# A change to a kernel

A Trainium2 kernel in Tile. Each change is traced through the code before it is run; then its result is given, and at the end why.

## The inputs

From the reference program:

~~~python
kernel_name = 'mk_adj_preln_d2_adj_512_a450c2'
def setup_inputs(seed: int = 0):
    np.random.seed(seed)
    _w = jnp.asarray
    def _rec_inputs():
        import jax
        import jax.numpy as jnp
        _gk = jax.random.key(seed)
        x = -0.0002928 + 1 * jax.random.normal(jax.random.fold_in(_gk, 1), (128, 128, 512), jnp.float32)
        _a = jax.random.bernoulli(jax.random.fold_in(_gk, 2), 0.03125, (128, 128, 128))
        _a = jnp.logical_or(_a, jnp.swapaxes(_a, -1, -2))
        _a = jnp.logical_or(_a, jnp.eye(128, dtype=bool))
        _af = _a.astype(jnp.float32)
        _af = _af * jax.random.uniform(jax.random.fold_in(_gk, 3), (128, 128, 128), jnp.float32, 0.05, 1)
        adj = _af
        _nm = jnp.ones((128, 128), dtype=bool)
        nodemask = jnp.where(_nm, 1.0, 0.0).astype(jnp.float32)
        return x, adj, nodemask
    x, adj, nodemask = _rec_inputs()
    def _L0_gnn_setup():
        import jax, jax.numpy as jnp
        import numpy as np
        B, N, DIN, DOUT, K = (4, 2048, 512, 512, 3)
        key = jax.random.key(seed)
        ks = jax.random.split(key, 8)
        X = jax.random.normal(ks[0], (B, N, DIN), dtype=jnp.float32)
        A = jax.random.uniform(ks[1], (B, N, N), dtype=jnp.float32)
        Wv = jax.random.normal(ks[2], (DIN, DOUT), dtype=jnp.float32) * 0.02
        bv = jax.random.normal(ks[3], (DOUT,), dtype=jnp.float32) * 0.02
        aw = jax.random.normal(ks[4], (2 * DOUT, 1), dtype=jnp.float32) * 0.05
        ab = jax.random.normal(ks[5], (1,), dtype=jnp.float32) * 0.05
        Wk = jax.random.normal(ks[6], (K, DIN, DOUT), dtype=jnp.float32) * 0.02
        bk = jax.random.normal(ks[7], (K, DOUT), dtype=jnp.float32) * 0.02
        return {'X': X, 'A': A, 'Wv': Wv, 'bv': bv, 'aw': aw, 'ab': ab, 'Wk': Wk, 'bk': bk}
    _L0_gnn_all = _L0_gnn_setup()
    _L0_gnn_in = {k: v for k, v in _L0_gnn_all.items() if k in ('Wv', 'bv', 'aw', 'ab', 'Wk', 'bk', )}
    del _L0_gnn_all
    def _L1_gnn_setup():
        import jax, jax.numpy as jnp
        import numpy as np
        B, N, IN_DIM, ATT_DIM = (2, 8192, 512, 512)
        key = jax.random.key(seed)
        k1, k2, k3, k4 = jax.random.split(key, 4)
        X = jax.random.normal(k1, (B, N, IN_DIM), dtype=jnp.float32)
        adj = jax.random.uniform(k2, (B, N, N), dtype=jnp.float32)
        mask = jnp.ones((B, N), dtype=jnp.float32)
        Wqk = jax.random.normal(k3, (IN_DIM, 2 * ATT_DIM), dtype=jnp.float32) / np.sqrt(IN_DIM)
        Wv = jax.random.normal(k4, (IN_DIM, IN_DIM), dtype=jnp.float32) / np.sqrt(IN_DIM)
        return {'X': X, 'adj': adj, 'mask': mask, 'Wqk': Wqk, 'Wv': Wv}
    _L1_gnn_all = _L1_gnn_setup()
    _L1_gnn_in = {k: v for k, v in _L1_gnn_all.items() if k in ('Wqk', 'Wv', )}
    del _L1_gnn_all
    return {
        "x": x,
        "adj": adj,
        "nodemask": nodemask,
        "L0_gnn_Wv": _L0_gnn_in["Wv"],
        "L0_gnn_bv": _L0_gnn_in["bv"],
        "L0_gnn_aw": _L0_gnn_in["aw"],
        "L0_gnn_ab": _L0_gnn_in["ab"],
        "L0_gnn_Wk": _L0_gnn_in["Wk"],
        "L0_gnn_bk": _L0_gnn_in["bk"],
        "L1_gnn_Wqk": _L1_gnn_in["Wqk"],
        "L1_gnn_Wv": _L1_gnn_in["Wv"],
    }
~~~

## The kernel

This version passes the check below.

~~~python
from contextlib import ExitStack
import concourse.bass as bass
import concourse.tile as tile
from concourse import mybir
from concourse.masks import make_identity
from concourse._compat import with_exitstack
FP = mybir.dt.float32
AF = mybir.ActivationFunctionType
OP = mybir.AluOpType
AX = mybir.AxisListType
@with_exitstack
def kernel_body(
    ctx: ExitStack,
    tc: tile.TileContext,
    x: bass.AP,
    adj: bass.AP,
    nodemask: bass.AP,
    wv0: bass.AP,
    bv0: bass.AP,
    aw: bass.AP,
    ab: bass.AP,
    wk: bass.AP,
    bk: bass.AP,
    wqk: bass.AP,
    wv1: bass.AP,
    out: bass.AP,
):
    nc = tc.nc
    B, N, D = x.shape
    K = wk.shape[0]
    P = 128
    DC = D // P
    HC = DC // 2
    HD = D // 2
    G = 2
    S32 = 32
    Q = P // S32
    NP = B // G
    EPS = 1e-5
    W2 = HD + 1
    assert N == P and B <= P and B % G == 0 and D == 4 * P and K == 3
    const = ctx.enter_context(tc.tile_pool(name="const", bufs=1))
    loads = ctx.enter_context(tc.tile_pool(name="loads", bufs=3))
    front = ctx.enter_context(tc.tile_pool(name="front", bufs=2))
    small = ctx.enter_context(tc.tile_pool(name="small", bufs=3))
    psum = ctx.enter_context(tc.tile_pool(name="psum", bufs=1, space=bass.MemoryType.PSUM))
    dram = ctx.enter_context(tc.tile_pool(name="dram", bufs=3, space=bass.MemoryType.DRAM))
    setup_ctx = ExitStack()
    setup = setup_ctx.enter_context(tc.tile_pool(name="setup", bufs=1))
    late, done = {}, {}
    a1, b1, c1, e1, a2, b2, c2, e2 = (psum.tile([P, D], FP, name=n) for n in
                                      ("a1", "b1", "c1", "e1", "a2", "b2", "c2", "e2"))
    set1, set2 = (a1, b1, c1, e1), (a2, b2, c2, e2)
    def bcast(ap, offset, n):
        return bass.AP(tensor=ap.tensor, offset=ap.offset + offset, ap=[[0, P], [1, n]])
    xg, ag, agb = {}, {}, {}
    def load_x(p):
        xg[p] = loads.tile([P, G, D], FP, name="xg")
        nc.sync.dma_start(xg[p], x[p * G:(p + 1) * G].rearrange("b n d -> n b d"))
    def load_adj(p):
        s = slice(p * G, (p + 1) * G)
        ag[p] = loads.tile([P, G, N], FP, name="ag")
        nc.sync.dma_start(ag[p], adj[s].rearrange("b n m -> n b m"))
        agb[p] = loads.tile([P, G, Q, S32], FP, name="agb", bufs=2)
        v = adj[s].rearrange("g (q b) (c i) -> c b (g q) i", b=S32, i=S32)
        for c in range(Q):
            nc.gpsimd.dma_start(agb[p][c * S32:(c + 1) * S32].rearrange("p g q i -> p (g q) i"), v[c])
    nc.scalar.preload_act_table_set("natural_log_exp_and_others")
    r2 = const.tile([P, DC, 2, W2], FP, name="r2")
    t2 = const.tile([P, 4, HC, W2], FP, name="t2")
    r10 = const.tile([P, DC, 2, 2, HD], FP, name="r10")
    t10 = const.tile([P, 4, HC, 2 * HD], FP, name="t10")
    rl = const.tile([P, DC, 2, 2, HD], FP, name="rl")
    tl = const.tile([P, 4, HC, 2 * HD], FP, name="tl")
    wqk_sb = tl.rearrange("p t c o -> p (t c o)").rearrange("p (c o) -> p c o", c=DC)
    wv0_sb = t10[:, :2].rearrange("p t c o -> p (t c) o")
    wqt = setup.tile([P, DC, Q, DC, S32], FP, name="wqt")
    wkt = setup.tile([P, DC, D], FP, name="wkt")
    aw_bc = setup.tile([P, 2, D], FP, name="aw_bc")
    awr = t10[0:1, 2].rearrange("p c o -> p (c o)")
    bkr = t10[:K, 3, 0]
    nm = setup.tile([B, N], FP, name="nm")
    ab_bc = setup.tile([P, 1], FP, name="ab_bc")
    awc = setup.tile([P, 2, DC], FP, name="awc")
    bvc = setup.tile([P, DC], FP, name="bvc")
    load_x(0)
    for c in range(DC):
        nc.sync.dma_start(wqk_sb[:, c, :], wqk[c * P:(c + 1) * P])
    nc.scalar.dma_start(awr, aw.rearrange("n o -> o n"))
    nc.gpsimd.dma_start(bvc, bv0.rearrange("(p c) -> p c", c=DC))
    nc.gpsimd.dma_start(awc, aw.rearrange("(a p c) o -> p a (c o)", a=2, c=DC))
    nc.gpsimd.dma_start(ab_bc, bcast(ab, 0, 1))
    nc.gpsimd.dma_start(nm, nodemask)
    nc.gpsimd.dma_start(bkr, bk)
    ident = const.tile([P, P], FP, name="ident")
    make_identity(nc, ident)
    eps = const.tile([P, 1], FP, name="eps")
    nc.vector.memset(eps, EPS)
    ones = const.tile([P, P], FP, name="ones")
    nc.vector.memset(ones, 1.0)
    bias_a = const.tile([P, 2, HD], FP, name="bias_a")
    bias_e = const.tile([P, 2, HD], FP, name="bias_e")
    nc.gpsimd.memset(bias_a[:, 0], 0.0)
    nc.gpsimd.memset(bias_e[:, 0], 0.0)
    def rows(dst, w):
        for c in range(DC):
            nc.sync.dma_start(dst[c * S32:(c + 1) * S32],
                              w[c * P:(c + 1) * P].rearrange("(f a) o -> a f o", a=S32))
    def rows_by_halves(dst, w):
        for nh in range(2):
            rows(dst[:, :, nh], w[:, nh * HD:(nh + 1) * HD])
    rows(wv0_sb, wv0)
    rows_by_halves(r2[:, :, :, :HD], wk[2])
    load_x(1)
    for k in range(2):
        rows_by_halves(r10[:, :, :, k, :], wk[1 - k])
    def spread(dst, col):
        nc.tensor.transpose(dst, col.to_broadcast([P, P]), ident)
    def combine(r, t):
        nc.vector.tensor_sub(t[0], r[0, 1], r[0, 0])
        nc.vector.tensor_sub(t[1], r[1, 1], t[0])
        nc.vector.tensor_sub(t[2], r[1, 1], r[0, 1])
        done["right"] = nc.vector.tensor_sub(t[3], r[1, 0], t[1]).ins
        return dict(zip((5, 6, 7, 4, 1, 2, 3), t + [r[0, 0], r[1, 0], r[1, 1]]))
    def halves(r):
        blocks = {(kh, nh): r[:, kh * HC:(kh + 1) * HC, nh] for kh in range(2) for nh in range(2)}
        return {at: b.rearrange("p c k o -> p c (k o)") if len(b.shape) == 4 else b
                for at, b in blocks.items()}
    cz = const.tile([P, 1], FP, name="cz")
    maskT = const.tile([P, B], FP, name="maskT")
    wscale = const.tile([P, B], FP, name="wscale")
    def attention_columns():
        for a, bank in enumerate((b2, c2)):
            nc.tensor.matmul(bank, ones[0:1, :], awr[:, a * D:(a + 1) * D], start=True, stop=True)
            nc.scalar.copy(aw_bc[:, a, :], bank)
        for f in range(DC):
            for a in range(2):
                junk = front.tile([P, D], FP, name="junk", bufs=1)
                nc.vector.scalar_tensor_tensor(junk, wv0_sb[:, f], 1.0, aw_bc[:, a, :], op0=OP.mult,
                                               op1=OP.mult, accum_out=r2[:, f, a, HD:W2])
    def attention_constant():
        ccol = small.tile([P, 2], FP, name="ccol", bufs=1)
        for a in range(2):
            nc.vector.scalar_tensor_tensor(awc[:, a], awc[:, a], 1.0, bvc, op0=OP.mult,
                                           op1=OP.mult, accum_out=ccol[:, a:a + 1])
        for a in range(2):
            nc.tensor.matmul(e2[:, 0:1], ones, ccol[:, a:a + 1], start=(a == 0), stop=(a == 1))
        nc.vector.tensor_add(cz, e2[:, 0:1], ab_bc)
    def masks():
        nc.tensor.transpose(a2[:, :B], nm, ident[:B, :B])
        nc.scalar.copy(maskT, a2[:, :B])
        nc.scalar.activation(wscale, maskT, AF.Copy, scale=float(D) ** -0.5)
    def bias():
        nc.tensor.matmul(b2, ones[:K, :], bkr, start=True, stop=True)
        nc.scalar.copy(bias_a[:, 1], b2[:, :HD])
        nc.vector.tensor_sub(bias_e[:, 1], b2[:, HD:], bias_a[:, 1])
    def weights_transposed():
        banks = [a2, e2, a1, b1, c1, e1]
        for c in range(DC):
            for a in range(2):
                bank = banks[(c * 2 + a) % len(banks)]
                pt = bank.rearrange("p (o i) -> p o i", o=DC)
                for o in range(DC):
                    at = a * D + o * P
                    nc.tensor.transpose(pt[:, o, :], wqk_sb[:, c, at:at + P], ident)
                if a:
                    nc.scalar.copy(wkt[:, :, c * P:(c + 1) * P], pt)
                else:
                    nc.scalar.copy(wqt[:, :, :, c, :], pt.rearrange("p o (f a) -> p o f a", f=Q))
    def score_matrix(f):
        bank = set1[f]
        for o in range(DC):
            nc.tensor.matmul(bank, wqt[:, o, f].rearrange("p c a -> p (c a)"), wkt[:, o],
                             start=(o == 0), stop=(o == DC - 1))
        nc.scalar.copy(rl[:, f, :, 0, :], bank.rearrange("p (h o) -> p h o", h=2))
    def norm_relu(src, name, pool, permuted=False, bufs=1):
        mv = small.tile([P, G, 2], FP, name="mv")
        for j in range(G):
            st = small.tile([P, 6], FP, name="st")
            nc.vector.bn_stats(st, src[:, j, :])
            nc.vector.bn_aggr(mv[:, j, :], st)
        mean, var = mv[:, :, 0], mv[:, :, 1]
        r = small.tile([P, 6, G], FP, name="r")
        nc.scalar.activation(r[:, 0], var, AF.Ln, bias=eps)
        nc.scalar.activation(r[:, 1], r[:, 0], AF.Exp, scale=-0.5)
        nc.vector.tensor_mul(r[:, 2], r[:, 1], r[:, 1])
        nc.vector.scalar_tensor_tensor(r[:, 3], var, EPS, r[:, 2], op0=OP.add, op1=OP.mult)
        nc.vector.tensor_scalar(r[:, 4], r[:, 3], -0.5, 1.5, op0=OP.mult, op1=OP.add)
        rs = small.tile([P, 2, G], FP, name="rs")
        nc.vector.tensor_mul(rs[:, 0], r[:, 1], r[:, 4])
        nc.vector.scalar_tensor_tensor(rs[:, 1], mean, -1.0, rs[:, 0], op0=OP.mult, op1=OP.mult)
        h = pool.tile([P, G, D], FP, name=name, bufs=bufs)
        for j in range(G):
            to, at = h[:, j, :], src[:, j, :]
            if permuted:
                to, at = unpermuted(to), at.rearrange("p (c f a) -> p c f a", c=DC, f=Q)
            nc.scalar.activation(to, at, AF.Relu, bias=rs[:, 1, j:j + 1], scale=rs[:, 0, j:j + 1])
        return h
    def unpermuted(h):
        return h.rearrange("p (f c a) -> p c f a", c=DC, f=Q)
    wcols = [const.tile([P, S32], FP, name=f"wcol{i}") for i in range(3)]
    for t in wcols:
        nc.gpsimd.memset(t, 0.0)
    HV, LEFT, Y2, PZ, T, TT, AT, X1, H2, LEFT2 = ({} for _ in range(10))
    def by_blocks(h):
        hd = dram.tile([G, P, D], FP, name="hd")
        nc.sync.dma_start(hd.rearrange("g n d -> n g d"), h)
        hv = front.tile([P, G, Q, P], FP, name="hv")
        v = hd.rearrange("g (q b) (c i) -> c b (g q) i", b=S32, i=P)
        for c in range(DC):
            at = hv[c * S32:(c + 1) * S32].rearrange("p g q i -> p (g q) i")
            done["hv"] = nc.sync.dma_start(at, v[c]).ins
        return hv
    def transposed(hv, dst):
        for j in range(G):
            nc.vector.transpose(dst[:, j].rearrange("p f (n b) -> p f n b", n=Q),
                                hv[:, j].rearrange("p n (f a) -> p f n a", f=Q))
    def transposed_by_pe(h, dst, banks):
        for j in range(G):
            pt = banks[j].rearrange("p (f n) -> p f n", f=Q)
            for f in range(Q):
                nc.tensor.transpose(pt[:, f, :], h[:, j, f * P:(f + 1) * P], ident)
            (nc.vector.tensor_copy if j else nc.scalar.copy)(dst[:, j], pt)
    def left_sums(hT, pool, name, bufs):
        blocks = {(j, kh): hT[:, j, kh * HC:(kh + 1) * HC].rearrange("p c n -> p (c n)")
                  for j in range(G) for kh in range(2)}
        s = pool.tile([P, 4, HC * N], FP, name=name, bufs=bufs)
        nc.vector.tensor_add(s[:, 0], blocks[1, 0], blocks[1, 1])
        nc.vector.tensor_sub(s[:, 1], s[:, 0], blocks[0, 0])
        nc.vector.tensor_sub(s[:, 2], blocks[0, 0], blocks[1, 0])
        done["left"] = nc.vector.tensor_sub(s[:, 3], blocks[0, 1], s[:, 1]).ins
        return dict(zip((5, 6, 7, 3, 1, 2, 4), [s[:, i] for i in range(4)] +
                        [blocks[0, 0], blocks[0, 1], blocks[1, 1]]))
    def strassen(banks, left, right, s, first, ends, steps={}):
        w = right[1].shape[-1]
        a, b, c, e = (t[:, :w] for t in banks)
        def product(bank, i, start=False):
            for k in range(HC):
                nc.tensor.matmul(bank, left[i][:, k * P:(k + 1) * P], right[i][:, k],
                                 start=(start and k == 0), stop=(k == HC - 1),
                                 skip_group_check=True)
            if i in steps:
                steps[i]()
        product(a, 1, first)
        nc.scalar.copy(b, a)
        product(e, 5, first)
        nc.scalar.copy(s[:, 0], e)
        product(b, 6)
        nc.scalar.copy(c, b)
        product(a, 2)
        ends[0, 0](a)
        product(c, 7)
        nc.scalar.copy(s[:, 1], c)
        ends[1, 1](e, s[:, 1])
        product(b, 3)
        ends[0, 1](b, s[:, 0])
        product(c, 4)
        ends[1, 0](c)
    def norm0(p):
        h = norm_relu(xg[p], "h", front)
        HV[p] = by_blocks(h)
    def begin(p):
        hT = front.tile([P, G, DC, N], FP, name="x")
        transposed(HV.pop(p), hT)
        LEFT[p] = left_sums(hT, front, "sx", 2)
    def y2(p):
        y = Y2[p] = front.tile([P, G, 2, W2], FP, name="y2")
        s = front.tile([P, 2, W2], FP, name="s2", bufs=1)
        strassen(set2, LEFT[p], right2, s, True, {
            (0, 0): lambda a: nc.scalar.copy(y[:, 0, 0], a),
            (1, 1): lambda e, t: nc.vector.tensor_add(y[:, 1, 1], e, t),
            (0, 1): lambda b, t: nc.vector.tensor_add(y[:, 0, 1], b, t),
            (1, 0): lambda c: nc.scalar.copy(y[:, 1, 0], c)})
        if p > 1:
            t = small.tile([P, G, S32], FP, name="pzt", bufs=1)
            nc.vector.transpose(t, y[:, :, 0, W2 - S32:])
            d = dram.tile([G, Q, S32], FP, name="pzd")
            nc.gpsimd.dma_start(d.rearrange("g q b -> q g b"), t[S32 - 1::S32])
            PZ[p] = front.tile([P, G, N], FP, name="pz", bufs=1)
            nc.gpsimd.dma_start(PZ[p].rearrange("p g n -> p (g n)"), bcast(d, 0, G * N))
        else:
            PZ[p] = a2[:, :G * N].rearrange("p (g n) -> p g n", g=G)
            for j in range(G):
                spread(PZ[p][:, j, :], y[:, j, 0, HD:])
    def attention(p, room):
        a, y, pz = ag.pop(p), Y2[p], PZ.pop(p)
        z = room.rearrange("p (g n) -> p g n", g=G)
        for j in range(G):
            nc.vector.tensor_scalar(z[:, j, :], pz[:, j, :], y[:, j, 1, HD:], cz, op0=OP.add, op1=OP.add)
        nc.vector.scalar_tensor_tensor(z, z, 0.2, z, op0=OP.mult, op1=OP.max)
        nc.scalar.activation(z, z, AF.Exp)
        d = small.tile([P, 2, G], FP, name="d")
        for j in range(G):
            nc.vector.scalar_tensor_tensor(z[:, j, :], z[:, j, :], 1.0, a[:, j, :], op0=OP.mult,
                                           op1=OP.mult, accum_out=d[:, 0, j:j + 1])
        nc.vector.tensor_scalar(d[:, 0], d[:, 0], 1e-12, None, op0=OP.add)
        nc.vector.reciprocal(d[:, 1], d[:, 0])
        t = T[p] = front.tile([P, G, N], FP, name="t", bufs=1)
        for j in range(G):
            done["t"] = nc.vector.tensor_scalar(t[:, j, :], z[:, j, :], d[:, 1, j:j + 1], None,
                                                op0=OP.mult).ins
        AT[p] = front.tile([P, G, N], FP, name="aT", bufs=3)
        nc.vector.transpose(AT[p].rearrange("p g n -> p (g n)"),
                            agb.pop(p).rearrange("p g q i -> p (g q i)"))
        for j in range(G):
            b = p * G + j
            nc.scalar.activation(AT[p][:, j, :], AT[p][:, j, :], AF.Copy, scale=maskT[:, b:b + 1])
    def t_transposed(p):
        t, tt = T.pop(p), front.tile([P, G, N], FP, name="tt", bufs=1)
        pt = a2[:, :G * N].rearrange("p (g n) -> p g n", g=G)
        for j in range(G):
            nc.tensor.transpose(pt[:, j, :], t[:, j, :], ident)
        nc.scalar.copy(tt, pt)
        TT[p] = tt
    def seed():
        nc.scalar.copy(a1, bias_a.rearrange("p k o -> p (k o)"))
        nc.scalar.copy(e1, bias_e.rearrange("p k o -> p (k o)"))
    blocks1 = [(0, 0, a1), (1, 1, e1), (0, 1, b1), (1, 0, c1)]
    def behind(what, op, *args):
        with tc.issue_after(done[what]):
            return op(*args)
    def y10(p, steps):
        s = front.tile([P, 2, D], FP, name="s0", bufs=1)
        strassen(set1, LEFT.pop(p), right10, s, False, {
            (0, 0): lambda a: None,
            (1, 1): lambda e, t: behind("left" if p else "t", nc.vector.tensor_add, e, e, t),
            (0, 1): lambda b, t: behind("left" if p else "t", nc.vector.tensor_add, b, b, t),
            (1, 0): lambda c: None}, steps)
        return s
    def inner(p):
        y = Y2.pop(p)
        z = front.tile([P, G, 2, HD], FP, name="zz", bufs=1)
        for j, nh, bank in blocks1:
            nc.tensor.matmul(bank[:, :HD], TT[p][:, j, :], y[:, j, nh, :HD], start=False, stop=True,
                             skip_group_check=True)
            nc.scalar.copy(z[:, j, nh], bank[:, :HD])
        return z
    def outer(p, z):
        tt, xs = TT.pop(p), xg.pop(p)
        hb = X1[p] = front.tile([P, G, D], FP, name="x1", bufs=3)
        for j, nh, bank in blocks1:
            nc.tensor.matmul(bank[:, HD:], tt[:, j, :], z[:, j, nh], start=False, stop=True,
                             skip_group_check=True)
        for j, nh, bank in blocks1:
            at = slice(nh * HD, (nh + 1) * HD)
            behind("left", nc.vector.scalar_tensor_tensor, hb[:, j, at], bank[:, HD:], 0.0,
                   xs[:, j, at], OP.max, OP.add)
    def aggregate(p, j, bank):
        to, h2 = bank, H2[p][:, j, :]
        if p == NP - 1:
            to, h2 = bank.rearrange("p (c f a) -> p c f a", c=DC, f=Q), unpermuted(h2)
        nc.tensor.matmul(to, AT[p][:, j, :], h2, start=True, stop=True)
    def layer1(p, steps={}):
        if p + 1 < NP:
            yv = late["p"].tile([P, G, 2, 2, HD], FP, name="yv")
        else:
            yv = t10[:, :2].rearrange("p t c o -> p (t c o)").rearrange(
                "p (j h k d) -> p j h k d", j=G, h=2, k=2)
        o = {(j, nh): yv[:, j, nh].rearrange("p k d -> p (k d)") for j in range(G) for nh in range(2)}
        s = late["p"].tile([P, 2, D], FP, name="s1")
        w = wcols[p % 3]
        last = p == NP - 1
        def end12(b, t):
            nc.vector.tensor_add(o[0, 1], b, t)
            aggregate(p, 0, a2)
            if last:
                score(p, yv, w, a2, 0)
                finish_graph(p, yv, w, 0, b1)
        def end22(e, t):
            nc.vector.tensor_add(o[1, 1], e, t)
            if last:
                end(t[:, :G])
        strassen(set2, LEFT2.pop(p), rightl, s, True, {
            (0, 0): lambda a: nc.scalar.copy(o[0, 0], a),
            (1, 1): end22,
            (0, 1): end12,
            (1, 0): lambda c: nc.scalar.copy(o[1, 0], c)}, steps)
        aggregate(p, 1, e2)
        if last:
            score(p, yv, w, e2, 1)
            finish_graph(p, yv, w, 1, c1)
        else:
            score(p, yv, w, a2, 0)
            score(p, yv, w, e2, 1)
        return yv, w, s
    def finish_graph(p, yv, w, j, bank):
        pw = bank[:, :G * N].rearrange("p (g n) -> p g n", g=G)
        spread(pw[:, j, :], w[:, j:j + 1])
        finish(small.tile([P, G], FP, name="peak"), p, yv, w, pw, slice(j, j + 1))
    def score(p, yv, w, agg, j):
        junk = front.tile([P, D], FP, name="junk", bufs=1)
        b = p * G + j
        nc.vector.scalar_tensor_tensor(
            junk.rearrange("p (k d) -> p k d", k=2), agg.rearrange("p (k d) -> p k d", k=2),
            wscale[:, b:b + 1], yv[:, j, :, 0, :], op0=OP.mult, op1=OP.mult,
            accum_out=w[:, j:j + 1])
    def spread_scores(col):
        t = small.tile([P, S32], FP, name="pwt", bufs=1)
        nc.vector.transpose(t, col)
        d = dram.tile([G, Q, S32], FP, name="pwd")
        for j in range(G):
            nc.gpsimd.dma_start(d[j], t[j::S32])
        dst = front.tile([P, G, N], FP, name="pw", bufs=1)
        nc.gpsimd.dma_start(dst.rearrange("p g n -> p (g n)"), bcast(d, 0, G * N))
        return dst
    def finish(peak, p, yv, ws, pw, graphs=slice(0, G)):
        w = ws[:, :6 * G].rearrange("p (k g) -> p k g", g=G)
        js = range(G)[graphs]
        nc.vector.tensor_reduce(peak[:, graphs], pw[:, graphs, :], AX.X, OP.max, negate=True)
        for j in js:
            ej = front.tile([P, N], FP, name="ej")
            nc.scalar.activation(ej, pw[:, j, :], AF.Exp, bias=peak[:, j:j + 1],
                                 accum_out=w[:, 2, j:j + 1])
        w = w[:, :, graphs]
        nc.vector.tensor_add(w[:, 3], w[:, 0], peak[:, graphs])
        nc.scalar.activation(w[:, 4], w[:, 3], AF.Exp)
        nc.vector.reciprocal(w[:, 5], w[:, 2])
        nc.vector.tensor_mul(w[:, 3], w[:, 4], w[:, 5])
        x1 = X1[p]
        for at, j in enumerate(js):
            o = x1[:, j, :].rearrange("p (k d) -> p k d", k=2)
            nc.vector.scalar_tensor_tensor(o, yv[:, j, :, 1, :], w[:, 3, at:at + 1], o,
                                           op0=OP.mult, op1=OP.add)
        nc.sync.dma_start(out[p * G:(p + 1) * G][graphs].rearrange("b n d -> n b d"), x1[:, graphs])
    ends = []
    def end(peak):
        while ends:
            finish(peak, *ends.pop())
    h0 = norm_relu(xg[0], "h", front, True)
    weights_transposed()
    hT0 = front.tile([P, G, DC, N], FP, name="x")
    transposed_by_pe(h0, hT0, (a2, e2))
    attention_columns()
    attention_constant()
    bias()
    LEFT[0] = left_sums(hT0, front, "sx", 2)
    score_matrix(0)
    score_matrix(1)
    masks()
    right2 = combine(halves(r2), [t2[:, i] for i in range(4)])
    with tc.issue_after(done["right"]):
        norm0(1)
    right10 = combine(halves(r10), [t10[:, i] for i in range(4)])
    with tc.issue_after(done["right"]), tc.issue_after(done["hv"]):
        for p in range(2):
            load_adj(p)
        y2(0)
        attention(0, front.tile([P, D], FP, name="junk", bufs=1)[:, :G * N])
        load_x(2)
        load_adj(2)
        rows_by_halves(rl[:, :, :, 1, :], wv1)
    score_matrix(2)
    score_matrix(3)
    seed()
    for p in range(NP + 1):
        if p < NP:
            def lefts():
                if p + 1 < NP:
                    behind("t", begin, p + 1)
                if p > 0:
                    behind("left", hidden_left)
            def hidden_left():
                X2 = late["p"].tile([P, G, DC, N], FP, name="x2")
                transposed(HV2, X2)
                LEFT2[p - 1] = left_sums(X2, late["p"], "sx2", 1)
            s0 = y10(p, {1: lefts, 6: lambda: t_transposed(p)})
            end(s0[:, 0, :G])
            z = inner(p)
            if p + 1 < NP:
                y2(p + 1)
            outer(p, z)
            if p == 0:
                setup_ctx.close()
                late["p"] = ctx.enter_context(tc.tile_pool(name="late", bufs=1))
            if p + 1 < NP:
                seed()
            H2[p] = norm_relu(X1[p], "h2", late["p"], p == NP - 1)
            if p + 1 < NP:
                HV2 = by_blocks(H2[p])
            if p + 2 < NP:
                norm0(p + 2)
            if p + 3 < NP:
                load_x(p + 3)
                load_adj(p + 3)
        room = None
        if p > 0:
            def last_left():
                hT = front.tile([P, G, DC, N], FP, name="x")
                transposed_by_pe(H2[p], hT, (b1, c1))
                LEFT2[p] = left_sums(hT, front, "sx", 2)
            yv, w, s = layer1(p - 1, {3: last_left} if p == NP - 1 else {})
            if p < NP:
                ends.append((p - 1, yv, w, spread_scores(w)))
            room = s[:, 0, :G * N]
        if p + 1 < NP:
            attention(p + 1, front.tile([P, D], FP, name="junk", bufs=1)[:, :G * N]
                      if room is None else room)
        if p == 0:
            rightl = behind("t", combine, halves(rl), [tl[:, i] for i in range(4)])
_INS = ['x', 'adj', 'nodemask', 'L0_gnn_Wv', 'L0_gnn_bv', 'L0_gnn_aw', 'L0_gnn_ab', 'L0_gnn_Wk',
        'L0_gnn_bk', 'L1_gnn_Wqk', 'L1_gnn_Wv']
def kernel(**inputs):
    import numpy as _np
    import concourse.bacc as _bacc
    import concourse.tile as _tile
    from concourse import mybir as _mybir
    from concourse.bass_utils import run_bass_kernel_spmd as _run
    nc = _bacc.Bacc("TRN2", target_bir_lowering=False, num_devices=1)
    arrays, args = {}, []
    for name in _INS:
        a = _np.ascontiguousarray(inputs[name])
        arrays[f"in_{name}_dram"] = a
        args.append(nc.dram_tensor(f"in_{name}_dram", a.shape, _mybir.dt.from_np(a.dtype), kind="ExternalInput").ap())
    args.append(nc.dram_tensor("out_0_dram", inputs['x'].shape, _mybir.dt.float32, kind="ExternalOutput").ap())
    with _tile.TileContext(nc) as tc:
        kernel_body(tc, *args)
    r = _run(nc, [arrays], core_ids=[0])
    return r.results[0]["out_0_dram"]
~~~

## The check

Each version is built for the chip and then run in the instruction-level simulator with its race detector on. The run must end, and the outputs must be finite and agree with the reference within bounds. A version can fail by a data race, a semaphore race, a deadlock, NaN or inf, wrong values, a read of memory that it has not written, or a refusal by the build. The simulator fills memory that was never written with NaN and refuses most reads of bytes that still belong to an earlier tile. Tile gives a tile its slot at its first write; tiles of one tag take their slots in the order in which the code first writes them, while other ready work may be reordered; a deadlock over slots is found when the kernel is built. The race detector takes semaphore waits and drains, with what follows from them, as order. Queue order serves between TensorE's matmuls and transposes, except in the row-tile case below; on another engine it does not order a compute instruction's write after an earlier compute instruction's read, whatever the distance. It also counts as data races, when nothing orders them, two engines on one PSUM bank and 32-partition quadrant, reads included; two matmuls from different row tiles of one tiling mode into one bank and quadrant; and two Pool instructions in which different Q7 cores both read or both write the same 16 partitions, the cores being counted from each operand's start partition. A wait on an engine's compute instruction covers its earlier compute instructions. Most reads of SBUF or PSUM bytes last written under another tensor's name are refused, padding included.

## Change 1, to the kernel above

~~~diff
--- before.py
+++ after.py
@@ -194,7 +194,8 @@
             to, at = h[:, j, :], src[:, j, :]
             if permuted:
                 to, at = unpermuted(to), at.rearrange("p (c f a) -> p c f a", c=DC, f=Q)
-            nc.scalar.activation(to, at, AF.Relu, bias=rs[:, 1, j:j + 1], scale=rs[:, 0, j:j + 1])
+            done[name] = nc.scalar.activation(to, at, AF.Relu, bias=rs[:, 1, j:j + 1],
+                                              scale=rs[:, 0, j:j + 1]).ins
         return h
     def unpermuted(h):
         return h.rearrange("p (f c a) -> p c f a", c=DC, f=Q)
@@ -371,7 +372,7 @@
             if last:
                 end(t[:, :G])
         strassen(set2, LEFT2.pop(p), rightl, s, True, {
-            (0, 0): lambda a: nc.scalar.copy(o[0, 0], a),
+            (0, 0): lambda a: behind("h2", nc.scalar.copy, o[0, 0], a),
             (1, 1): end22,
             (0, 1): end12,
             (1, 0): lambda c: nc.scalar.copy(o[1, 0], c)}, steps)
@@ -459,6 +460,8 @@
                     behind("t", begin, p + 1)
                 if p > 0:
                     behind("left", hidden_left)
+                if p + 2 < NP:
+                    behind("left", norm0, p + 2)
             def hidden_left():
                 X2 = late["p"].tile([P, G, DC, N], FP, name="x2")
                 transposed(HV2, X2)
@@ -477,8 +480,6 @@
             H2[p] = norm_relu(X1[p], "h2", late["p"], p == NP - 1)
             if p + 1 < NP:
                 HV2 = by_blocks(H2[p])
-            if p + 2 < NP:
-                norm0(p + 2)
             if p + 3 < NP:
                 load_x(p + 3)
                 load_adj(p + 3)
~~~

### Trace

1. The hunks, in diff order.
 - Hunk 1: `norm_relu` stores its last Relu instruction in `done[name]`, under key "h" or "h2".
 - Hunk 2: in `layer1`, the ScalarE copy of product sum `a` (bank a2) into `o[0, 0]` is wrapped in `behind("h2", ...)`.
 - Hunk 3: `lefts` gains `behind("left", norm0, p + 2)`, guarded by p + 2 < NP. It touches tags h, hd, hv, mv, st, r, rs.
 - Hunk 4: the later `norm0(p + 2)` is removed.

2. Is `xg[p + 2]` present when the moved `norm0` runs? For p=0, `load_x(2)` precedes the loop. For p=1, `load_x(3)` comes from trip 0's `load_x(p + 3)`. A middle trip p=30 reads xg[32], loaded in trip 29. The last call is p=61 and reads xg[63], loaded in trip 60. All present.

3. Tag hv has two slots in `front`. The new order of first writes is HV[1], HV[2] (trip 0, lefts), HV2 of graph pair 0, HV[3] (trip 1, lefts), HV2 of pair 1.
 - HV[3] reuses HV[2]'s slot. `begin(2)` in trip 1 reads HV[2], and it is traced before `norm0(3)`.
 - HV2 of pair 0 reuses HV[1]'s slot, read by `begin(1)` in trip 0.
 - HV2 of pair 1 reuses HV2 of pair 0's slot, read by `hidden_left` in trip 1.
 Every reader precedes the next claimant, so the rotation closes.

4. Tag h has one slot. `norm0(2)` rewrites it after the `hd` DMA of `norm0(1)` has read it, and that DMA waits for nothing in the loop. The edge to `done["left"]` points at a subtraction traced just before: with p=0 it is set by `begin(1)`, later by `hidden_left`. `norm0` does not alter that key. Nothing here points backwards.

5. Which instruction is `done["h2"]` when `layer1` reads it? In trip p, `H2[p] = norm_relu(X1[p], "h2", late["p"], ...)` is traced before `layer1(p - 1, ...)`. So in trip 1, `layer1(0)` puts its `o[0, 0]` copy behind the last Relu of H2[1]. Both instructions are on ScalarE, so the edge applies to the copy. In trace order the edge points to an earlier instruction. Can that Relu always be issued first?

6. The slot of H2: `norm_relu` has `bufs=1` by default and the call passes no other value, so `h = pool.tile([P, G, D], FP, name=name, bufs=bufs)` gives tag h2 one slot. H2[0] takes it in trip 0. H2[1]'s first write, its j=0 Relu, needs the slot freed, meaning every reader of H2[0] must be done.

7. The readers of H2[0] are the `by_blocks` DMA in trip 0 and `aggregate(p, j, bank)`, where `h2 = H2[p][:, j, :]` feeds the matmul. The aggregates of pair 0 are called from `layer1(0)`, in trip 1: `aggregate(p, 0, a2)` in `end12` and `aggregate(p, 1, e2)` after `strassen`. H2[1]'s Relus are therefore held until both aggregates have finished. In the passing version they could be delayed while `layer1(0)` went ahead, since no step of that layer required them.

8. What does `aggregate(0, 0, a2)` need? It writes the whole of bank a2 with `start=True`. The bank holds product sum `a` (products 1 and 2), whose last reader is the `ends[0, 0](a)` copy into `o[0, 0]`. That is a write after a read on the same bank, so the aggregate cannot precede the copy.

9. The chain in trip 1 is then:
 - copy of a2 to `o[0, 0]` waits for the last Relu of H2[1], by hunk 2;
 - that Relu waits for the single h2 slot, held by H2[0];
 - H2[0] is released only after `aggregate(0, 0, a2)`;
 - that matmul waits for the copy to have read a2.
 The cycle closes. Reordering cannot break it: each link is an explicit edge, a slot release or a data dependency. `late` has no second h2 slot.

10. Does trip 0 avoid it? Yes: `layer1` is not called with p=0, and H2[0] finds a free slot. At trip NP=64 the copy refers to H2[63], already written, with no newer H2, so it alone would be harmless. Trips 1 to 63 each contain the cycle.

11. The remaining places: `done["h"]` is never read. The new edge adds no operand, and the copy is still PSUM to SBUF on ScalarE. Tile sizes are unchanged, so space does not grow.

12. Weighing: the moved `norm0` appears sound. The `behind("h2", ...)` edge makes a cycle with the one-slot h2 tag, certain from trip 1 on. A cycle over slots is found when the kernel is built, before any simulated access. The forecast is a deadlock.

Verdict before the run: it deadlocks (chance of passing: 3 in 100).

### Result

The version deadlocked.

~~~text
DeadlockException: Deadlock detected!
Tile agb_927 (needed by I-928, InstDMACopy from kernel.py::67) is waiting for a slot of tag 'agb' (without tag= or offset=, a tile's tag is its name) of pool 'loads' (bufs=2); all of that tag's slots are held by agb_537, agb_710.
Tile aT_981 (needed by I-982, InstStreamTranspose from kernel.py::304) is waiting for a slot of tag 'aT' (without tag= or offset=, a tile's tag is its name) of pool 'front' (bufs=3); all of that tag's slots are held by aT_365, aT_555, aT_764.
Tile h2_696 (needed by I-697, InstActivation from kernel.py::197) is waiting for a slot of tag 'h2' (without tag= or offset=, a tile's tag is its name) of pool 'late' (bufs=1); all of that tag's slots are held by h2_523.
Tile xg_923 (needed by I-924, InstDMACopy from kernel.py::59) is waiting for a slot of tag 'xg' (without tag= or offset=, a tile's tag is its name) of pool 'loads' (bufs=3); all of that tag's slots are held by xg_369, xg_533, xg_706.
Tile ag_1142 (needed by I-1143, InstDMACopy from kernel.py::63) is waiting for a slot of tag 'ag' (without tag= or offset=, a tile's tag is its name) of pool 'loads' (bufs=3); all of that tag's slots are held by ag_535, ag_708, ag_925.
If the tiles on a line above must be live at the same time, raise bufs= for their tag or give some of them another tag.
  line 516, in kernel: with _tile.TileContext(nc) as tc:
~~~

## Trying a fix

Steps 6 to 9 found this. The line for tag 'h2' of pool 'late' (bufs=1) shows h2_696, needed by the Relu activation I-697, waiting while h2_523 holds the only slot; these are H2[1] and H2[0]. A repair can supply a second slot; that keeps the intended copy edge.

~~~diff
--- before.py
+++ after.py
@@ -478,5 +478,5 @@
             if p + 1 < NP:
                 seed()
-            H2[p] = norm_relu(X1[p], "h2", late["p"], p == NP - 1)
+            H2[p] = norm_relu(X1[p], "h2", late["p"], p == NP - 1, bufs=2)
             if p + 1 < NP:
                 HV2 = by_blocks(H2[p])
~~~

H2[p] now claims the slot of H2[p - 2], whose aggregates were traced in trip p - 1, so the Relu no longer waits for the copy behind it. The second slot adds 4096 bytes per partition; the pools then total about 201 KiB of roughly 208 KiB usable. The moved norm0 keeps the hv rotation closed, and agb still waits only for attention(p + 1), which needs no later load. A miscounted space total is the main risk, and a small one. Chance of passing: 90 in 100.

The patched version passed the check.

The run confirms that a second h2 slot ends the deadlock and that the pools still fit; it does not confirm the exact space total, and the patched version was not run on a chip. The patch cures the fault and keeps every hunk, at 4096 bytes more per partition. Taking `behind("h2", ...)` off the copy would also open the cycle, but would give up that part of the change.

## Why change 1 failed

The rule is slot accounting, shown by the message and the code: a tile's first write waits until a slot of its tag is free, so an edge to that write, or to a later write of the tile, also waits for the last readers of the tile that holds the slot. Before the change no edge tied the copy to H2[1], so `layer1(0)` could finish first and free the slot.

On a chip. The build stops while the instructions are being ordered, so no program exists and nothing reaches a chip.

The trace in hindsight. The forecast was right, and by the true cause. Steps 5 to 9 decided it, and they hold. Recounting finds NP = 64, the last moved `norm0` at p = 61, and the cycle in trips 1 to 63. The result settles the question at the end of step 5, whether the Relu can always go first: it cannot. The patched version, which keeps the moved `norm0`, supports steps 2 to 4. No step rested on left-out lines.

To carry over. When an ordering edge makes an instruction wait for a write of a tile, count that tag's slots and check whether a reader of the tile that held the slot before must itself wait, directly or through others, for the instruction that now waits.
